# A change to a kernel

A Trainium2 kernel in raw Bass. Each change is traced through the code before it is run; then its result is given, and at the end why.

## The inputs

From the reference program:

~~~python
kernel_name = 'mk_perceiver_d1_seqx_r2_171e0f'
~~~

The reference program's inputs, by name, type and shape:

~~~text
x: float32 [16, 64, 512]
ctx_1024: float32 [16, 1601, 512]
L0_xattn_Wq: float32 [512, 512]
L0_xattn_Wk: float32 [512, 512]
L0_xattn_Wv: float32 [512, 512]
L0_xattn_Wp: float32 [512, 512]
L0_xattn_bp: float32 [512]
L0_attn_Wq: float32 [512, 512]
L0_attn_bq: float32 [512]
L0_attn_Wk: float32 [512, 512]
L0_attn_bk: float32 [512]
L0_attn_Wv: float32 [512, 512]
L0_attn_bv: float32 [512]
L0_attn_Wo: float32 [512, 512]
L0_attn_bo: float32 [512]
L0_ffn_W_fc: float32 [2048, 512]
L0_ffn_W_proj: float32 [512, 2048]
~~~

## The kernel

This version passes the check below. Parts that the changes do not touch are left out, as marked.

~~~python
import numpy as np
import concourse.bass as bass
from concourse import mybir
from contextlib import ExitStack
F32 = mybir.dt.float32
F32R = mybir.dt.float32r
ALU = mybir.AluOpType
ACT = mybir.ActivationFunctionType
AX = mybir.AxisListType
B, N, M, D = 16, 64, 1601, 512
H, DH = 16, 32
FF = 2048
P = 128
DC = D // P
MP = M + M % 2
TOK = B * N
TT = TOK // P
# ... lines 18 to 23 left out
NBLK = H * DH // P
HB = P // DH
HQ = HB * N
# ... lines 27 to 30 left out
STORED = (B - 1) * N
# ... lines 32 to 34 left out
assert PLACES % RING == 0
ACT_N = KEYS + JT // 2
DVE_N = JT - JT // 2
TREE_N = 7
# ... lines 39 to 44 stand in the diff
    return P if t < JT - 1 else JL
def place(unit):
    return unit if unit < KEYS else unit + 1
def before_in_ring(unit):
# ... lines 49 to 69 left out
def three_passes(pe, out, left, right):
    for c in range(DC):
        for n, (a, b) in enumerate(((0, 0), (1, 0), (0, 1))):
            mm = pe.matmul(out, left(a, c), right(b, c),
                           start=(c == 0 and n == 0), stop=(c == DC - 1 and n == 2))
    return mm
def reached(eng, sem, count):
    if isinstance(count, int) and count <= 0:
        return
    eng.wait_ge(sem, count)
# ... lines 80 to 84 left out
class Context:
    def __init__(self, nc, ctx):
        self.raw = ctx.enter_context(nc.sbuf_tensor("y_raw", [P, DC * MP], F32))
        self.parts = ctx.enter_context(nc.sbuf_tensor("y_parts", [P, 2, DC, MP], F32R))
        self.keep = ctx.enter_context(nc.sbuf_tensor("w_keep", [P, 2, DC, D], F32R))
        raw = self.raw
        parts = self.parts[:].rearrange("p s c m -> p s (c m)")
        self.rows = raw[:, 0:DC * TOK]
        self.w_raw = raw[:, DC * TOK:DC * TOK + DC * D].rearrange("p (c e) -> p c e", c=DC)
        self.att = parts[:, :, 0:DC * TOK].rearrange("p s (c t) -> p s c t", c=DC)
        side = BY_QUARTER[-1] + TILES_LEFT * P
        assert side + D <= MP and 2 * D <= side
        self.w_side = [self.parts[:, :, :, at:at + D] for at in (side, 0, D)]
    def outputs(self, s, q):
        return self.parts[:, s, :, BY_QUARTER[q]:BY_QUARTER[q] + tiles_of(q) * P]
    def attended(self, s, c, t):
        at = BY_QUARTER[t // TILES] + t % TILES * P
        return self.parts[:, s, c, at:at + P]
# ... lines 103 to 108 left out
class Shared:
    def __init__(self, nc, ctx, context):
        sb = lambda n, s, d=F32: ctx.enter_context(nc.sbuf_tensor(n, s, d))
        sem = lambda n: ctx.enter_context(nc.semaphore(n))
        self.wk_s, self.wv_s = context.keep, sb("wv_s", [P, 2, DC, D], F32R)
        self.k_sb = sb("k_sb", [P, 2, MK])
        self.context = context
        self.y_in = [sem(f"y_in{q}") for q in range(KC)]
        self.y_hi_ok, self.y_lo_ok = sem("y_hi_ok"), sem("y_lo_ok")
        self.q_out = sem("q_out")
def prologue(nc, x, yT, wq, wk, wv, q_dram, sh, ident, ones):
    ctx = ExitStack()
    with ctx:
        sb = lambda n, s, d=F32: ctx.enter_context(nc.sbuf_tensor(n, s, d))
        sem = lambda n: ctx.enter_context(nc.semaphore(n))
        HALF = TT // 2
# ... lines 125 to 129 left out
        xnT = sb("p_xnT", [P, DC, TOK])
# ... lines 131 to 136 left out
        x_in, wq_in = [sem("p_x_in0"), sem("p_x_in1")], sem("p_wq_in")
        w_in = [sem("p_wk_in"), sem("p_wv_in")]
        ident_ok, ln_step, root_ok, xn_ok = sem("p_ident"), sem("p_ln_step"), sem("p_root"), sem("p_xn")
        xt_ps, xt_ok, q_ps, q_ok = sem("p_xt_ps"), sem("p_xt_ok"), sem("p_q_ps"), sem("p_q_ok")
        w_hi = sem("p_w_hi")
        block = ctx.enter_context(nc.Block())
        @block.sync
        def _(sp):
            for half in range(2):
                at = slice(half * HALF * P, (half + 1) * HALF * P)
                sp.dma_start(x_rows[:, half * HALF:(half + 1) * HALF],
                             x[at].rearrange("(t p) d -> p t d", p=P)).then_inc(x_in[half], 16)
            sp.dma_start(wq_sb[:], wq.rearrange("(c p) e -> p c e", p=P)).then_inc(wq_in, 16)
            for q in range(KC):
                at, w = kchunk(q)
                sp.dma_start(y.raw[:, DC * at:DC * (at + w)], yT[0, :, DC * at:DC * (at + w)]).then_inc(sh.y_in[q], 16)
            for n, w in enumerate((wk, wv)):
                sp.dma_start(wraw[:, n], w.rearrange("(c p) e -> p c e", p=P)).then_inc(w_in[n], 16)
            for i in range(NBLK):
                sp.wait_ge(q_ok, 2 * i + 2)
                sp.dma_start(q_dram[:, i, :], qs[:, i]).then_inc(sh.q_out, 16)
        @block.gpsimd
        def _(pool):
            pool.memset(ident[:], 0.0).then_inc(ident_ok, 1)
# ... lines 161 to 166 left out
        def _(dve):
            for t in range(TT):
                if t % HALF == 0:
                    dve.wait_ge(x_in[t // HALF], 16)
# ... lines 171 to 184 left out
            dve.tensor_scalar(ve[:, 3, :], ve[:, 4, :], -0.5, 1.5, ALU.mult, ALU.add).then_inc(ln_step, 1)
# ... lines 186 to 188 left out
            for t in range(TT):
                dve.tensor_scalar(x_rows[:, t, :], x_rows[:, t, :], mv[:, t, 0:1], ve[:, 4, t:t + 1],
                                  ALU.subtract, ALU.mult).then_inc(xn_ok, 1)
            for q in range(KC):
                dve.wait_ge(sh.y_hi_ok, q + 1)
                dve.tensor_tensor(y.part(1, q), y.quarter(q), y.part(0, q).bitcast(F32),
                                  ALU.subtract).then_inc(sh.y_lo_ok, 1)
            for n, dst in enumerate((sh.wk_s, sh.wv_s)):
                dve.wait_ge(w_hi, n + 1)
                dve.tensor_tensor(dst[:, 1], wraw[:, n], dst[:, 0].bitcast(F32), ALU.subtract)
        @block.scalar
        def _(act):
            act.wait_ge(ln_step, 2 * TT + 1)
            act.activation(ve[:, 1, :], ve[:, 0, :], ACT.Sqrt).then_inc(root_ok, 1)
            for t in range(TT):
                act.wait_ge(xt_ps, t + 1)
                act.activation(xnT[:, :, t * P:(t + 1) * P],
                               ps[t % 4][:].rearrange("p (c q) -> p c q", c=DC), ACT.Copy).then_inc(xt_ok, 1)
            def weights(n):
                act.wait_ge(w_in[n], 16)
                act.activation((sh.wk_s, sh.wv_s)[n][:, 0], wraw[:, n], ACT.Copy).then_inc(w_hi, 1)
            def high(q):
                act.wait_ge(sh.y_in[q], 16)
                act.activation(y.part(0, q), y.quarter(q), ACT.Copy).then_inc(sh.y_hi_ok, 1)
# ... lines 213 to 221 left out
        def _(pe):
            pe.wait_ge(ident_ok, 2)
            for t in range(TT):
# ... lines 225 to 227 left out
                for c in range(DC):
                    mm = pe.transpose(ps[t % 4][:, c * P:(c + 1) * P], x_rows[:, t, c * P:(c + 1) * P], ident[:])
# ... lines 230 to 232 left out
            for n in range(NQ):
                i, half = n // 2, n % 2
                if n >= 4:
                    pe.wait_ge(q_ok, n - 3)
                for c in range(DC):
# ... lines 238 to 244 stand in the diff
        sem = lambda n: ctx.enter_context(nc.semaphore(n))
        y, k_sb = sh.context, sh.k_sb
        y_in, y_hi_ok, y_lo_ok = sh.y_in, sh.y_hi_ok, sh.y_lo_ok
        v_sb = sb("v_sb", [P, JT, D])
        q_sb = sb("q_sb", [P, NBLK, N])
        prob = sb("prob", [P, NBLK, JT, HQ])
        fold = sb("fold", [P, NBLK + 1, HQ])
        peak_rows = sb("peak_rows", [P, HQ])
        peak = sb("peak", [P, 2])
        rec = sb("rec", [P, N])
        o_sb = sb("o_sb", [P, NBLK, N])
        ring = [ctx.enter_context(nc.psum_tensor(f"ring{i}", [P, 512], F32)) for i in range(RING)]
        s_ps = ctx.enter_context(nc.psum_tensor("s_ps", [P, HB, 512], F32))
        small_ps = ctx.enter_context(nc.psum_tensor("small_ps", [P, 512], F32))
        turned, spread = small_ps[:, 0:HQ], small_ps[:, HQ:2 * HQ]
        full, act_out, dve_out = sem("ring_full"), sem("ring_act_out"), sem("ring_dve_out")
        q_in, s_full, s_out = sem("q_in"), sem("s_full"), sem("s_out")
        tree, turn_ok, peak_ok = sem("tree"), sem("turn_ok"), sem("peak_ok")
        spread_ok, row_ok, sub_ok, exp_ok = sem("spread_ok"), sem("row_ok"), sem("sub_ok"), sem("exp_ok")
# ... lines 264 to 269 stand in the diff
        def bank(unit):
            return ring[place(unit) % RING]
        def last_bank(i):
            return ring[i] if i < RING else small_ps
# ... lines 274 to 276 left out
        def row(n):
# ... lines 278 to 288 left out
        def _(sp):
            def load(batch, q):
                at, w = kchunk(q)
                sp.dma_start(y.raw[:, DC * at:DC * (at + w)],
                             yT[bass.ds(batch, 1), :, DC * at:DC * (at + w)].rearrange("a p m -> (a p) m")
                             ).then_inc(y_in[q], 16)
            def load_q(batch):
                sp.dma_start(q_sb[:], q_dram[:, :, bass.ds(batch * N, N)]).then_inc(q_in, 16)
            def store(batch):
                sp.wait_ge(o_out, NBLK * (batch + 1))
                sp.dma_start(o_dram[:, :, bass.ds(batch * N, N)], o_sb[:]).then_inc(o_stored, 16)
            sp.wait_ge(sh.q_out, 16 * NBLK)
            load_q(0)
            with sp.Fori(0, B - 1) as b:
                for q in range(KC):
                    sp.wait_ge(y_lo_ok, KC * b + q + 1)
                    load(b + 1, q)
                sp.wait_ge(s_full, 2 * NBLK * (b + 1))
                load_q(b + 1)
                store(b)
            sp.wait_ge(y_lo_ok, KC * B)
            sp.dma_start(y.w_raw, wp.rearrange("(c p) e -> p c e", p=P)).then_inc(wp_in, 16)
            sp.wait_ge(o_stored, 16 * (B - 1))
# ... lines 312 to 317 stand in the diff
                done, at = len(PIECES) * (NBLK * b + i), SUMS * (NBLK * b + i)
                acc = fold[:, i, :]
                pool.wait_ge(turn_ok, NBLK * b + i + 1)
                pool.wait_ge(exp_ok, done + 1)
                pool.tensor_tensor(acc, prob[:, i, 0, :], prob[:, i, 1, :], ALU.add).then_inc(sum_step, 1)
                for t in range(2, JT):
# ... lines 324 to 327 left out
                    pool.tensor_tensor(acc[0:m], acc[0:m], prob[0:m, i, t, :], ALU.add).then_inc(sum_step, 1)
            with pool.Fori(0, B) as b:
# ... lines 330 to 332 left out
        def _(act):
            def key(b, i, c):
                if c == 0:
                    reached(act, s_full, 2 * NBLK * b + 2 * i - 2)
                at, w = kchunk(c)
                unit = KC * i + c
                act.wait_ge(full, UNITS * b + unit + 1)
                act.activation(k_sb[:, i % 2, at:at + w], bank(unit)[:, 0:w], ACT.Copy).then_inc(act_out, 1)
            def value(b, t):
                if t == 1:
                    reached(act, pv_ok, NBLK * b)
                act.wait_ge(full, UNITS * b + KEYS + t + 1)
                act.activation(v_sb[:, t, :], bank(KEYS + t)[:], ACT.Copy).then_inc(act_out, 1)
            def score(b, i, h):
                a, z = half_tiles(h)
                if h == 0:
                    reached(act, pv_ok, NBLK * b + i + 1 - NBLK)
                act.wait_ge(s_full, 2 * NBLK * b + 2 * i + h + 1)
                act.activation(prob[:, i, a:z, :].rearrange("p t (g q) -> p t g q", g=HB),
                               s_ps[:, :, 0:(z - a) * N].rearrange("p g (t q) -> p t g q", q=N),
                               ACT.Copy).then_inc(s_out, 1)
# ... lines 354 to 359 left out
            def high(b, q):
                act.wait_ge(y_in[q], 16 * (b + 1))
                act.wait_ge(full, UNITS * (b - 1) + KEYS + LAST_V[q] + 1)
                act.activation(y.part(0, q), y.quarter(q), ACT.Copy).then_inc(y_hi_ok, 1)
            def gather(q):
                act.wait_ge(o_back[q], 16)
                act.wait_ge(full, UNITS * (B - 1) + KEYS + LAST_V[q] + 1)
# ... lines 367 to 384 left out
            def values_phase(b, more):
# ... lines 386 to 395 left out
                else:
                    act.wait_ge(wp_in, 16)
                    act.activation(y.keep[:, 0], y.w_raw, ACT.Copy).then_inc(wp_hi, 1)
# ... lines 399 to 425 left out
            act.wait_ge(o_out, NBLK * B)
            act.activation(last_part(0), o_sb[:], ACT.Copy).then_inc(out_hi, 1)
        @block.vector
        def _(dve):
            def value(b, t):
                if t == 0:
                    reached(dve, pv_ok, NBLK * b)
                m = jtile(t)
                dve.wait_ge(full, UNITS * b + KEYS + t + 1)
                dve.tensor_copy(v_sb[0:m, t, :], bank(KEYS + t)[0:m, :]).then_inc(dve_out, 1)
            def wide(i):
                return fold[:, i::NBLK - i, :]
            def largest(b, i, h):
                at = TREE_N * (NBLK * b + i)
                if h == 0:
                    reached(dve, pv_ok, NBLK * b + i + 1 - NBLK)
                    dve.wait_ge(s_out, 2 * NBLK * b + 2 * i + 1)
                    dve.tensor_tensor(wide(i), prob[:, i, 0:2, :], prob[:, i, 2:4, :], ALU.max).then_inc(tree, 1)
                    dve.wait_ge(tree, at + 1)
                    dve.tensor_tensor(wide(i), wide(i), prob[:, i, 4:6, :], ALU.max).then_inc(tree, 1)
                    return
                dve.wait_ge(s_out, 2 * NBLK * b + 2 * i + 2)
                for n, t in enumerate((6, 8, 10)):
                    dve.wait_ge(tree, at + 2 + n)
                    dve.tensor_tensor(wide(i), wide(i), prob[:, i, t:t + 2, :], ALU.max).then_inc(tree, 1)
# ... lines 451 to 460 left out
            def subtract(b, i):
                dve.wait_ge(row_ok, NBLK * b + i + 1)
                for n in range(len(PIECES)):
                    dve.tensor_tensor(piece(i, n), piece(i, n), row(n), ALU.subtract).then_inc(sub_ok, 1)
            def output(b, i, at=small_ps, share=rec[:]):
# ... lines 466 to 468 left out
                dve.wait_ge(rec_ok, block + 1)
                if i == 0:
                    reached(dve, o_stored, 16 * b)
                dve.tensor_tensor(o_sb[:, i, :], at[:, 0:N], share, ALU.mult).then_inc(o_out, 1)
# ... lines 473 to 479 stand in the diff
                                  ALU.subtract).then_inc(y_lo_ok, 1)
            def keys_phase(b, past):
                if past:
# ... lines 483 to 487 left out
                for i in (1, 2):
                    peaks(b, i - 1)
                    largest(b, i, 0)
                    subtract(b, i - 1)
# ... lines 492 to 494 left out
            def values_phase(b, more):
# ... lines 496 to 498 left out
                subtract(b, 2)
# ... lines 500 to 506 left out
                subtract(b, 3)
                value(b, 8)
                if more:
# ... lines 510 to 516 stand in the diff
                else:
                    gather(0)
                value(b, 12)
                if more:
# ... lines 521 to 525 left out
            with dve.Fori(1, B - 1) as b:
                keys_phase(b, True)
                values_phase(b, True)
            keys_phase(B - 1, True)
            values_phase(B - 1, False)
            output(B - 1, 0, last_bank(0), q_sb[:, 0, :])
            gather(2)
            output(B - 1, 1, last_bank(1), q_sb[:, 1, :])
            output(B - 1, 2, last_bank(2), q_sb[:, 2, :])
            output(B - 1, 3, last_bank(3), q_sb[:, 3, :])
            dve.wait_ge(out_hi, len(BY_QUARTER) + 1)
            dve.tensor_tensor(last_part(1), o_sb[:], last_part(0).bitcast(F32), ALU.subtract)
        @block.tensor
        def _(pe):
            def emptied(b, unit):
# ... lines 541 to 543 left out
                if u >= KEYS and (u - KEYS) % 2 == 0:
                    reached(pe, dve_out, DVE_N * b + (u - KEYS) // 2 + 1)
                elif u >= KEYS:
                    reached(pe, act_out, ACT_N * b + KEYS + (u - KEYS) // 2 + 1)
                else:
                    reached(pe, act_out, ACT_N * b + u + 1)
            def keys(b, i, c):
# ... lines 551 to 555 left out
                three_passes(pe, bank(unit)[:, 0:w], lambda s, d: sh.wk_s[:, s, d, i * P:(i + 1) * P],
                             lambda s, d: y.parts[:, s, d, at:at + w]).then_inc(full, 1)
            def values(b, t):
                m = jtile(t)
                emptied(b, KEYS + t)
                three_passes(pe, bank(KEYS + t)[0:m, :], lambda s, d: y.parts[:, s, d, t * P:t * P + m],
                             lambda s, d: sh.wv_s[:, s, d, :]).then_inc(full, 1)
            def scores(b, i, h):
# ... lines 564 to 569 left out
                for t in range(a, z):
                    for g in range(HB):
                        rows = slice(g * DH, (g + 1) * DH)
# ... lines 573 to 577 left out
            def turn(b, i):
# ... lines 579 to 591 left out
            def weigh(b, i, at=small_ps):
                block = NBLK * b + i
                if i == 0:
                    pe.wait_ge(act_out, ACT_N * (b + 1))
                    pe.wait_ge(dve_out, DVE_N * (b + 1))
                pe.wait_ge(exp_ok, len(PIECES) * (block + 1))
                for t in range(JT):
                    m = jtile(t)
                    for g in range(HB):
                        pe.matmul(at[g * DH:(g + 1) * DH, 0:N], v_sb[0:m, t, (HB * i + g) * DH:(HB * i + g + 1) * DH],
                                  prob[0:m, i, t, g * N:(g + 1) * N], start=(t == 0), stop=(t == JT - 1))
                pe.wait_ge(sum_step, SUMS * (block + 1))
                for g in range(HB):
                    mm = pe.matmul(at[g * DH:(g + 1) * DH, N:2 * N], ones[:, 0:DH], fold[:, i, g * N:(g + 1) * N],
                                   start=True, stop=True)
                mm.then_inc(pv_ok, 1)
            def batch(b, past):
# ... lines 609 to 620 left out
                if past:
                    small_output(b - 1, 0)
                    weigh(b - 1, 1)
                keys(b, 1, 3)
                for i in (2, 3):
# ... lines 626 to 630 left out
                    turn(b, i - 2)
# ... lines 632 to 636 left out
                    if past:
                        small_rows(b, i - 2)
                        weigh(b - 1, i)
# ... lines 640 to 646 left out
                turn(b, 2)
# ... lines 648 to 651 left out
                    values(b, t)
                small_rows(b, 2)
                turn(b, 3)
                values(b, 6)
# ... lines 656 to 671 stand in the diff
        self.product, self.turn = product, turn
        self.xn = rows.rearrange("p (t d) -> p t d", t=TT)
        self.stats, self.mv, self.ve = sb("stats", [P, TT, 6]), sb("mv", [P, TT, 2]), sb("ve", [P, 5, TT])
        self.biased, self.added, self.step, self.var_ok, self.root_ok = (
# ... lines 676 to 682 stand in the diff
    def pe_turn(self, pe, tiles):
        for t in tiles:
            pe.wait_ge(self.xn_ok, t + 1)
            if t >= 4:
                pe.wait_ge(self.lo_ok, t - 3)
            for c in range(DC):
                mm = pe.transpose(self.turn[t % 4][:, c * P:(c + 1) * P], self.xn[:, t, c * P:(c + 1) * P],
                                  self.ident[:])
            mm.then_inc(self.turned, 1)
    def act_root(self, act, half):
        at = slice(half * self.HALF, (half + 1) * self.HALF)
        act.wait_ge(self.var_ok, half + 1)
        act.activation(self.ve[:, 1, at], self.ve[:, 0, at], ACT.Sqrt).then_inc(self.root_ok, 1)
    def act_high(self, act, tiles):
        for t in tiles:
            act.wait_ge(self.turned, t + 1)
            act.activation(self.xnT[:, 0, :, t * P:(t + 1) * P],
                           self.turn[t % 4].rearrange("p (c q) -> p c q", c=DC), ACT.Copy).then_inc(self.hi_ok, 1)
    def dve_low(self, dve, tiles):
        for t in tiles:
            dve.wait_ge(self.hi_ok, t + 1)
            dve.tensor_tensor(self.xnT[:, 1, :, t * P:(t + 1) * P],
                              self.turn[t % 4].rearrange("p (c q) -> p c q", c=DC),
                              self.xnT[:, 0, :, t * P:(t + 1) * P].bitcast(F32), ALU.subtract).then_inc(self.lo_ok, 1)
    def dve_add(self, dve, tiles):
# ... lines 708 to 714 stand in the diff
            self.n += 1
    def dve_norm(self, dve, half):
        mv, ve, step = self.mv, self.ve, self.step
        tiles = range(half * self.HALF, (half + 1) * self.HALF)
        at = slice(half * self.HALF, (half + 1) * self.HALF)
# ... lines 720 to 733 left out
        dve.tensor_scalar(ve[:, 3, at], ve[:, 4, at], -0.5, 1.5, ALU.mult, ALU.add).then_inc(step, 1)
        self.n += 1
        dve.wait_ge(step, self.n)
        dve.tensor_tensor(ve[:, 4, at], ve[:, 2, at], ve[:, 3, at], ALU.mult).then_inc(step, 1)
        self.n += 1
        dve.wait_ge(step, self.n)
        for t in tiles:
            dve.tensor_scalar(self.xn[:, t, :], self.x[:, t, :], mv[:, t, 0:1], ve[:, 4, t:t + 1],
                              ALU.subtract, ALU.mult).then_inc(self.xn_ok, 1)
def attention_and_feed_forward(nc, x, bp, attn_w, attn_b, wo, bo, alibi, w_ffn, context, x_sb, xnT, ident, out):
    CHAIN = 3
    FB = FF // P
    STEPS, BETA = 5, 0.9
    GROUPS = [range(0, 4), range(4, 6), range(6, 8)]
    LAST_TILES = GROUPS[-1]
    BANKS = [(0, 1, 2, 3), (0, 1), (2, 3)]
    ALL = len(GROUPS) * FB
# ... lines 751 to 753 left out
    RAW, WIDE, OWN, HELD, AS, HS, HB = 3, 6, 5, 13, 2, 3, 4
# ... lines 755 to 757 left out
    HALF = OutputAndNorm.HALF
    AHEAD = 2
    EARLY = 1
    QK = 2 * NBLK * 2
    ctx = ExitStack()
    with ctx:
        sb = lambda n, s, d=F32: ctx.enter_context(nc.sbuf_tensor(n, s, d))
# ... lines 765 to 778 stand in the diff
            sa = lambda n, s, d=F32: attn.enter_context(nc.sbuf_tensor(n, s, d))
            qT, kT = sa("qT", [P, NBLK, TOK]), sa("kT", [P, NBLK, TOK])
            al_sb = sa("al_sb", [P, 4, 4 * N])
            w_qk = sa("aw_raw", [P, 2, DC, D])
# ... lines 783 to 787 left out
        bp_row, bo_row = bias_rows[:, 0:D], bias_rows[:, D:2 * D]
        w_raw, w_s = [w_qk[:, 0], w_qk[:, 1], context.w_raw], context.w_side
        v_sb = context.rows.rearrange("p (t d) -> p t d", t=TT)
        v_sw = w_qk[:].rearrange("p a c e -> p (a c) e")
        pT = context.w_raw.rearrange("p c e -> p (c e)").rearrange("p (k j b n) -> p k j b n", k=2, j=H // 2, b=2)
        att = xnT
        relu, sq = context.w_raw[:, 0:2], context.w_raw[:, 2:4]
# ... lines 795 to 801 stand in the diff
        wo_in, wo_hi, wo_lo, al_in = sem("wo_in"), sem("wo_hi"), sem("wo_lo"), sem("al_in")
        sw_in = [sem(f"sa_sw_in{n}") for n in range(TT // 2)]
        s_full, s_out, max_ok, sub_ok, exp_ok = sem("sa_s_full"), sem("sa_s_out"), sem("sa_max"), sem("sa_sub"), sem("sa_exp")
        sum_ok, rec_ok, pr_ok = sem("sa_sum"), sem("sa_rec"), sem("sa_pr")
        turned, pT_ok, pv_ok, o_hi, o_lo = (sem("sa_turned"), sem("sa_pT"), sem("sa_pv"), sem("sa_o_hi"), sem("sa_o_lo"))
        w_in = [sem(f"f_w_in{n}") for n in range(RAW)]
        w_hi, w_lo, h_full, relu_ok, sq_ok, h_hi, h_lo = (sem("f_w_hi"), sem("f_w_lo"), sem("f_h_full"), sem("f_relu"),
                                                          sem("f_sq"), sem("f_h_hi"), sem("f_h_lo"))
        y_part, y_out, spike, done, stored = (sem("f_y_part"), sem("f_y_out"), sem("f_spike"), sem("f_done"),
                                              sem("f_stored"))
        last_first = sem("f_last_first")
        block = ctx.enter_context(nc.Block())
        def att_tile(a, c, t):
            return att[:, a, c, t * P:(t + 1) * P]
        def turn_bank(t, n):
            bank = t_bank if t < 5 else wide[2 * ((t - 5) % 2) + n]
# ... lines 818 to 820 left out
        def qk_bank(u):
            return wide[u % 4] if u < 8 else t_bank if u == 9 else ring
        def v_bank(t):
            return t_bank if t == 1 else ring
# ... lines 825 to 828 left out
        def place_of(load):
            slot = load % HELD
            if slot < WIDE:
                return context.parts[:].rearrange("p s c m -> p s (c m)")[:, :, slot * 2 * D:(slot + 1) * 2 * D]
# ... lines 833 to 835 left out
            return context.keep[:].rearrange("p s c e -> p s (c e)")[:, :, at:at + 2 * D]
# ... lines 837 to 840 left out
        def _(sp):
            def swapped(pair):
                at = slice(2 * pair, 2 * pair + 2)
                sp.wait_ge(v_out, 2 * pair + 2)
# ... lines 845 to 860 stand in the diff
                swapped(pair)
            sp.wait_ge(s_full, TT)
            for n in range(LOADS):
                if n >= RAW:
                    sp.wait_ge(w_lo, n - RAW + 1)
                sp.dma_start(f_raw[:, n % RAW, :], w_ffn[n % FB]).then_inc(w_in[n % RAW], 16)
            for t in range(TT):
                sp.wait_ge(done, t + 1)
                sp.dma_start(out[t * P:(t + 1) * P, :], x_sb[:, t, :]).then_inc(stored, 16)
            sp.wait_ge(stored, 16 * TT)
        @block.gpsimd
        def _(pool):
            def subtract(t):
                k = t % CHAIN
                pool.wait_ge(max_ok, t + 1)
                pool.tensor_tensor(sc[:, k], sc[:, k], small[:, k, 0, :].unsqueeze(2).broadcast_to((P, H, N)),
                                   ALU.subtract).then_inc(sub_ok, 1)
            def divide(t):
                k = t % CHAIN
                pool.wait_ge(rec_ok, t + 1)
                pool.tensor_tensor(sc[:, k], sc[:, k], small[:, k, 2, :].unsqueeze(2).broadcast_to((P, H, N)),
# ... lines 882 to 890 stand in the diff
                pool.tensor_tensor(x_sb[:, t, :], x_sb[:, t, :], bo_row, ALU.add).then_inc(so.biased, 1)
            subtract(0)
            subtract(1)
            divide(0)
            subtract(2)
            divide(1)
            divide(2)
            subtract(3)
            divide(3)
            subtract(4)
            subtract(5)
            divide(4)
            divide(5)
            subtract(6)
            divide(6)
            subtract(7)
            divide(7)
            for n in range(LOADS):
                w = place_of(n)
                pool.wait_ge(w_hi, n + 1)
                pool.tensor_tensor(w[:, 1], f_raw[:, n % RAW, :], w[:, 0].bitcast(F32), ALU.subtract).then_inc(w_lo, 1)
        @block.scalar
        def _(act):
            def attention_weights(n):
                act.wait_ge(aw_in[n], 16)
                act.activation(w_s[n][:, 0], w_raw[n], ACT.Copy).then_inc(aw_hi, 1)
# ... lines 917 to 924 left out
            def copy(t, n):
                if n == 0:
                    reached(act, pv_ok, t - 1)
# ... lines 928 to 944 left out
                if n >= HS:
                    act.wait_ge(y_part, n - HS + 1)
                act.activation(h_s[:, n % HS, 0, 0:w], sq[:, n % AS, 0:w], ACT.Copy).then_inc(h_hi, 1)
            co.act_root(act, 0)
# ... lines 949 to 955 stand in the diff
                qk(u)
            co.act_high(act, range(HALF, TT))
            attention_weights(2)
            for u in range(4, 8):
                qk(u)
            act.wait_ge(wo_in, 16)
            act.activation(context.keep[:, 0], context.w_raw, ACT.Copy).then_inc(wo_hi, 1)
# ... lines 963 to 1010 left out
            for n in range(ALL + 1):
                if n == EARLY:
                    so.act_high(act, range(HALF, TT))
                if n < ALL:
# ... lines 1015 to 1018 left out
                    act.activation(relu[:, n % AS, 0:w], h_ps[n % HB][:, 0:w], ACT.Relu).then_inc(relu_ok, 1)
# ... lines 1020 to 1030 left out
        def _(dve):
            def attention_weights(n):
                dve.wait_ge(aw_hi, n + 1)
                dve.tensor_tensor(w_s[n][:, 1], w_raw[n], w_s[n][:, 0].bitcast(F32), ALU.subtract).then_inc(aw_lo, 1)
            def value(t):
                dve.wait_ge(v_full, t + 1)
                dve.tensor_tensor(v_sb[:, t, :], v_bank(t), bv_sb[:], ALU.add).then_inc(v_out, 1)
            def soft(t):
# ... lines 1039 to 1042 left out
                elif t == CHAIN - 1:
                    dve.wait_ge(so.biased, TT)
                dve.scalar_tensor_tensor(sc[:, k].rearrange("p (g i) n -> p g (i n)", g=4), s_ps[:, :, 0:4 * N],
                                         SCALE, al_sb[:], ALU.mult, ALU.add).then_inc(s_out, 1)
                dve.wait_ge(s_out, t + 1)
                dve.tensor_reduce(small[:, k, 0, :], sc[:, k], AX.X, ALU.max).then_inc(max_ok, 1)
            def normal(t):
                k = t % CHAIN
                dve.wait_ge(exp_ok, t + 1)
                dve.tensor_reduce(small[:, k, 1, :], sc[:, k], AX.X, ALU.add).then_inc(sum_ok, 1)
                dve.wait_ge(sum_ok, t + 1)
                dve.reciprocal(small[:, k, 2, :], small[:, k, 1, :]).then_inc(rec_ok, 1)
            def low(t):
                dve.wait_ge(o_hi, t + 1)
                for a in range(2):
                    dst = att[:, :, a::2, t * P:(t + 1) * P].rearrange("p s i (b q) -> p s b i q", b=2)
                    ins = dve.tensor_tensor(dst[:, 1], o_ps[:, a], dst[:, 0].bitcast(F32), ALU.subtract)
                ins.then_inc(o_lo, 1)
            def neuron(t, k, y, total):
                if k == 0:
                    return dve.tensor_scalar(total, y, LEVELS[0], None, ALU.is_gt)
                if k == STEPS:
                    return dve.scalar_tensor_tensor(x_sb[:, t, :], total, 1.0 / STEPS, x_sb[:, t, :],
                                                    ALU.mult, ALU.add)
                return dve.scalar_tensor_tensor(total, y, LEVELS[k], total, ALU.is_gt, ALU.add)
# ... lines 1068 to 1080 left out
            def square(n):
# ... lines 1082 to 1085 left out
                dve.scalar_tensor_tensor(sq[:, n % AS, 0:w], h_ps[n % HB][:, 0:w], 0.0, relu[:, n % AS, 0:w],
                                         ALU.max, ALU.mult).then_inc(sq_ok, 1)
            def hidden_low(n):
                w = tokens(n)[1]
                dve.wait_ge(h_hi, n + 1)
                dve.tensor_tensor(h_s[:, n % HS, 1, 0:w], sq[:, n % AS, 0:w], h_s[:, n % HS, 0, 0:w].bitcast(F32),
                                  ALU.subtract).then_inc(h_lo, 1)
            co.dve_add(dve, range(HALF))
# ... lines 1094 to 1102 stand in the diff
            attention_weights(2)
            dve.wait_ge(bv_in, 16)
            dve.wait_ge(al_in, 16)
            value(0)
# ... lines 1107 to 1110 left out
            dve.tensor_tensor(context.keep[:, 1], context.w_raw, context.keep[:, 0].bitcast(F32),
                              ALU.subtract).then_inc(wo_lo, 1)
# ... lines 1113 to 1135 left out
            so.dve_add(dve, range(0, 1))
            low(4)
            so.dve_add(dve, range(1, 2))
            normal(7)
            low(5)
            so.dve_add(dve, range(2, 3))
            low(6)
            so.dve_add(dve, range(3, 4))
# ... lines 1144 to 1183 left out
        def _(pe):
            def cross_out(tiles):
                for t in tiles:
                    if t >= 4:
                        pe.wait_ge(co.added, t - 3)
                    co.pe_product(pe, t, context.attended, context.keep)
            def qk(u):
                half, n, i = qk_unit(u)
                pe.wait_ge(aw_lo, n + 1)
                pe.wait_ge(co.lo_ok, HALF * (half + 1))
                if u < 4:
                    pe.wait_ge(co.added, HALF + u + 1)
# ... lines 1196 to 1203 left out
                three_passes(pe, qk_bank(u), lambda a, c: w_s[n][:, a, c, i * P:(i + 1) * P],
                             lambda a, c: xnT[:, a, c, half * 512:(half + 1) * 512]).then_inc(qk_full, 1)
            def value(t):
                pe.wait_ge(aw_lo, 3)
                if t < 2:
                    pe.wait_ge(co.lo_ok, TT)
# ... lines 1210 to 1215 left out
            def scores(t):
                if t % HALF == 0:
                    pe.wait_ge(qk_out, 8 * (t // HALF + 1))
                reached(pe, s_out, t)
                for i in range(4):
                    for g in range(4):
                        rows = slice(g * DH, (g + 1) * DH)
# ... lines 1223 to 1227 left out
            def transposes(t, n):
# ... lines 1229 to 1234 left out
                elif t < 7:
                    pe.wait_ge(s_out, TT)
# ... lines 1237 to 1244 left out
            def weigh(t):
                if t % 2 == 0:
                    pe.wait_ge(sw_in[t // 2], 32)
                pe.wait_ge(pT_ok, 2 * t + 2)
                reached(pe, o_lo, t)
                for pair in range(2):
                    for b in range(2):
                        for a in range(2):
                            rows, i = slice(a * N, (a + 1) * N), 2 * pair + a
                            for g in range(4):
                                v = v_sb if a == b else v_sw
                                mm = pe.matmul(o_ps[g * DH:(g + 1) * DH, a, b, pair, :],
                                               v[rows, t, (4 * i + g) * DH:(4 * i + g + 1) * DH],
                                               pT[rows, t % 2, 2 * g + pair, b, :], start=True, stop=True)
                mm.then_inc(pv_ok, 1)
            def self_out(t):
# ... lines 1261 to 1270 left out
                so.pe_product(pe, t, att_tile, context.keep)
            def hidden(n):
                at, w = tokens(n)
                pe.wait_ge(w_lo, load_of(n) + 1)
                if n >= HB:
                    pe.wait_ge(sq_ok, n - HB + 1)
                elif n >= 1:
                    pe.wait_ge(so.added, TT - HB + n + 1)
                if n == 0 or n == FB:
                    pe.wait_ge(so.lo_ok, TT if n else HALF)
                fc = place_of(load_of(n)).rearrange("p s (m c f) -> p s m c f", m=2, c=DC)
                three_passes(pe, h_ps[n % HB][:, 0:w], lambda a, c: fc[:, a, 0, c, :],
                             lambda a, c: xnT[:, a, c, at]).then_inc(h_full, 1)
            def project(n):
# ... lines 1285 to 1290 left out
                for k, bank in enumerate(BANKS[group]):
                    for m, (a, b) in enumerate(((0, 0), (1, 0), (0, 1))):
                        mm = pe.matmul(y_ps[bank], h_s[:, n % HS, a, k * P:(k + 1) * P],
                                       place_of(load_of(n))[:, b, D:2 * D],
                                       start=(f == 0 and m == 0), stop=(f == FB - 1 and m == 2))
# ... lines 1296 to 1304 stand in the diff
            for u in range(4, 8):
                qk(u)
            value(0)
            scores(0)
# ... lines 1309 to 1319 left out
            weigh(0)
# ... lines 1321 to 1324 left out
            weigh(1)
# ... lines 1326 to 1333 left out
            weigh(2)
# ... lines 1335 to 1339 left out
            weigh(3)
# ... lines 1341 to 1345 left out
            weigh(4)
# ... lines 1347 to 1349 left out
            weigh(5)
# ... lines 1351 to 1353 left out
            weigh(6)
# ... lines 1355 to 1358 left out
            weigh(7)
            self_out(5)
            so.pe_turn(pe, range(HALF))
            self_out(6)
            self_out(7)
            for n in range(ALL + AHEAD):
                if n < ALL:
                    hidden(n)
                if n == EARLY:
                    so.pe_turn(pe, range(HALF, TT))
                if n >= AHEAD:
                    project(n - AHEAD)
def perceiver(nc, x, yT, xwq, xwk, xwv, xwp, xbp, awq, abq, awk, abk, awv, abv, awo, abo, w_ffn, alibi,
              out, q_dram, o_dram):
    ctx = ExitStack()
    with ctx:
        sb = lambda n, s, d=F32: ctx.enter_context(nc.sbuf_tensor(n, s, d))
        ident, ones = sb("ident", [P, P]), sb("ones", [P, P])
        context = Context(nc, ctx)
# ... lines 1378 to 1384 stand in the diff
                                   xnT, ident, out)
def kernel(x, ctx_1024, L0_xattn_Wq, L0_xattn_Wk, L0_xattn_Wv, L0_xattn_Wp, L0_xattn_bp, L0_attn_Wq, L0_attn_bq,
           L0_attn_Wk, L0_attn_bk, L0_attn_Wv, L0_attn_bv, L0_attn_Wo, L0_attn_bo, L0_ffn_W_fc, L0_ffn_W_proj):
    import concourse.bacc as bacc
    from concourse.bass_utils import run_bass_kernel_spmd
    y = np.zeros((B, D, MP), np.float32)
    y[:, :, :M] = np.asarray(ctx_1024).transpose(0, 2, 1)
    y = y.reshape(B, DC, P, MP).transpose(0, 2, 1, 3)
    quarters = [y[:, :, :, at:at + w].reshape(B, P, DC * w) for at, w in map(kchunk, range(KC))]
    fc = np.asarray(L0_ffn_W_fc).reshape(FF // P, P, DC, P).transpose(0, 3, 2, 1).reshape(FF // P, P, D)
# ... lines 1395 to 1398 left out
    def turn(w):
# ... lines 1400 to 1402 left out
    arrays = {
        "x": np.asarray(x).reshape(TOK, D), "yT": np.concatenate(quarters, axis=2),
        "xwq": L0_xattn_Wq, "xwk": L0_xattn_Wk, "xwv": L0_xattn_Wv, "xwp": L0_xattn_Wp, "xbp": L0_xattn_bp,
        "awq": turn(L0_attn_Wq), "abq": columns(L0_attn_bq), "awk": turn(L0_attn_Wk), "abk": columns(L0_attn_bk),
        "awv": turn(L0_attn_Wv), "abv": L0_attn_bv, "awo": turn(L0_attn_Wo), "abo": L0_attn_bo,
        "w_ffn": np.stack([fc, proj], axis=2).reshape(FF // P, P, 2 * D), "alibi": bias,
# ... lines 1409 to 1415 left out
    q_dram = nc.dram_tensor("q_scratch", (P, NBLK, TOK), F32, kind="Internal").ap()
    o_dram = nc.dram_tensor("o_scratch", (P, NBLK, STORED), F32, kind="Internal").ap()
    perceiver(nc, **given, out=out, q_dram=q_dram, o_dram=o_dram)
    result = run_bass_kernel_spmd(nc, [arrays], core_ids=[0])
    return result.results[0]["out"].reshape(B, N, D)
~~~

## The check

Each version is built for the chip and then run in the instruction-level simulator with its race detector on. The run must end, and the outputs must be finite and agree with the reference within bounds. A version can fail by a data race, a semaphore race, a deadlock, NaN or inf, wrong values, a read of memory that it has not written, or a refusal by the build. The simulator fills memory that was never written with NaN and refuses most reads of bytes that still belong to an earlier tile.

## Change 1, to the kernel above

~~~diff
--- before.py
+++ after.py
@@ -39,6 +39,7 @@
 PIECES = ((0, 4), (4, 8), (8, JT))
 SUMS = JT - 1
 LAST_V = (3, 6, 9, JT - 1)
+AHEAD_OUT = 2
 def kchunk(c):
     return c * KW, KW if c < KC - 1 else KWL
 def jtile(t):
@@ -238,7 +239,7 @@
                     mm = pe.matmul(ps[n % 4][:], wq_sb[:, c, i * P:(i + 1) * P],
                                    xnT[:, c, half * 512:half * 512 + 512], start=(c == 0), stop=(c == DC - 1))
                 mm.then_inc(q_ps, 1)
-def cross_attention(nc, yT, q_dram, o_dram, wp, sh, ident, ones):
+def cross_attention(nc, x, yT, q_dram, o_dram, wp, sh, ident, ones):
     ctx = ExitStack()
     with ctx:
         sb = lambda n, s, d=F32: ctx.enter_context(nc.sbuf_tensor(n, s, d))
@@ -264,6 +265,7 @@
         sum_step, pv_ok, rec_ok, o_out, o_stored = (sem("sum_step"), sem("pv_ok"), sem("rec_ok"), sem("o_out"),
                                                     sem("o_stored"))
         wp_in, out_hi, wp_hi = sem("wp_in"), sem("out_hi"), sem("wp_hi")
+        wp_lo, out_lo, x_in = sem("wp_lo"), sem("out_lo"), sem("x_early")
         o_back = [sem(f"o_back{q}") for q in range(len(BY_QUARTER))]
         o_raw = y.rows.rearrange("p (c t) -> p c t", c=DC)
         block = ctx.enter_context(nc.Block())
@@ -312,6 +314,9 @@
             for q in range(len(BY_QUARTER)):
                 at = stored(q)
                 sp.dma_start(o_raw[:, :, at], o_dram[:, :, at]).then_inc(o_back[q], 16)
+            sp.wait_ge(wp_lo, 1)
+            sp.dma_start(y.w_raw, x[0:DC * P].rearrange("(t p) d -> p t d", p=P)).then_inc(x_in, 16)
+            sp.wait_ge(x_in, 16)
         @block.gpsimd
         def _(pool):
             def totals(b, i):
@@ -473,7 +478,7 @@
             def gather(q):
                 dve.wait_ge(out_hi, q + 1)
                 dve.tensor_tensor(stored_part(1, q), o_raw[:, :, stored(q)], stored_part(0, q).bitcast(F32),
-                                  ALU.subtract)
+                                  ALU.subtract).then_inc(out_lo, 1)
             def low(b, q):
                 dve.wait_ge(y_hi_ok, KC * b + q + 1)
                 dve.tensor_tensor(y.part(1, q), y.quarter(q), y.part(0, q).bitcast(F32),
@@ -510,7 +515,8 @@
                     low(b + 1, 1)
                 else:
                     dve.wait_ge(wp_hi, 1)
-                    dve.tensor_tensor(y.keep[:, 1], y.w_raw, y.keep[:, 0].bitcast(F32), ALU.subtract)
+                    dve.tensor_tensor(y.keep[:, 1], y.w_raw, y.keep[:, 0].bitcast(F32),
+                                      ALU.subtract).then_inc(wp_lo, 1)
                 value(b, 10)
                 if more:
                     low(b + 1, 2)
@@ -656,16 +662,25 @@
                 spread_peaks(b, 3)
                 for t in range(7, JT):
                     values(b, t)
+            def out_ahead(t):
+                pe.wait_ge(wp_lo, 1)
+                pe.wait_ge(out_lo, 1)
+                pe.wait_ge(s_out, 2 * NBLK * B)
+                three_passes(pe, s_ps[:, t, :], lambda s, d: y.attended(s, d, t), lambda s, d: y.keep[:, s, d, :])
             batch(0, False)
             with pe.Fori(1, B - 1) as b:
                 batch(b, True)
             batch(B - 1, True)
+            out_ahead(0)
             small_rows(B - 1, 3)
-            for i in range(NBLK):
-                weigh(B - 1, i, last_bank(i))
+            weigh(B - 1, 0, last_bank(0))
+            weigh(B - 1, 1, last_bank(1))
+            weigh(B - 1, 2, last_bank(2))
+            weigh(B - 1, 3, last_bank(3))
+            out_ahead(1)
 class OutputAndNorm:
     HALF = TT // 2
-    def __init__(self, nc, ctx, tag, x, xnT, rows, ident, product, turn):
+    def __init__(self, nc, ctx, tag, x, xnT, rows, ident, product, turn, there=0):
         sb = lambda n, s, d=F32: ctx.enter_context(nc.sbuf_tensor(f"{tag}_{n}", s, d))
         sem = lambda n: ctx.enter_context(nc.semaphore(f"{tag}_{n}"))
         self.x, self.xnT, self.ident = x, xnT, ident
@@ -676,7 +691,7 @@
             sem("biased"), sem("added"), sem("step"), sem("var"), sem("root"))
         self.xn_ok, self.full, self.turned, self.hi_ok, self.lo_ok = (
             sem("xn_ok"), sem("full"), sem("turned"), sem("hi_ok"), sem("lo_ok"))
-        self.n = 0
+        self.n, self.there = 0, there
     def pe_product(self, pe, t, attended, w):
         three_passes(pe, self.product[t], lambda a, c: attended(a, c, t),
                      lambda a, c: w[:, a, c, :]).then_inc(self.full, 1)
@@ -708,7 +723,7 @@
         x = self.x
         for t in tiles:
             dve.wait_ge(self.biased, t + 1)
-            dve.wait_ge(self.full, t + 1)
+            reached(dve, self.full, t + 1 - self.there)
             dve.tensor_tensor(x[:, t, :], self.product[t], x[:, t, :], ALU.add).then_inc(self.added, 1)
             dve.wait_ge(self.added, t + 1)
             dve.bn_stats(self.stats[:, t, :], x[:, t, :]).then_inc(self.step, 1)
@@ -765,14 +780,14 @@
         sem = lambda n: ctx.enter_context(nc.semaphore(n))
         bv_sb, b_col = sb("bv_sb", [P, D]), sb("b_col", [P, 2, NBLK])
         small = sb("sa_small", [P, CHAIN, 3, H])
-        s_ps = ctx.enter_context(nc.psum_tensor("wide_banks", [P, 4, 512], F32))
         t_bank = ctx.enter_context(nc.psum_tensor("t_bank", [P, 512], F32))[:]
         o_banks = ctx.enter_context(nc.psum_tensor("o_banks", [P, 2, 512], F32))
+        s_ps = ctx.enter_context(nc.psum_tensor("wide_banks", [P, 4, 512], F32))
         ring = ctx.enter_context(nc.psum_tensor("ring_bank", [P, 512], F32))[:]
         wide = [s_ps[:, n, :] for n in range(4)]
         o_bank = [o_banks[:, n, :] for n in range(2)]
         o_ps = o_banks[:, :, 0:4 * N].rearrange("p a (b i q) -> p a b i q", b=2, i=2)
-        co = OutputAndNorm(nc, ctx, "co", x_sb, xnT, context.rows, ident, wide + wide, [t_bank] + o_bank + [ring])
+        co = OutputAndNorm(nc, ctx, "co", x_sb, xnT, context.rows, ident, wide + wide, [t_bank] + o_bank + [ring], AHEAD_OUT)
         so = OutputAndNorm(nc, ctx, "so", x_sb, xnT, context.rows, ident,
                            [ring] * HALF + [t_bank, ring, t_bank, o_bank[0]], wide)
         with ExitStack() as attn:
@@ -795,7 +810,7 @@
         y_sb = context.rows.rearrange("p (t d) -> p t d", t=TT)
         acc = y_sb[:, len(GROUPS[0]):]
         y_ps, h_ps = wide, [o_bank[1], ring, t_bank, o_bank[0]]
-        x_in, bp_in, bo_in, b_in, bv_in = [sem(f"x_in{n}") for n in range(4)], sem("bp_in"), sem("bo_in"), sem("b_in"), sem("bv_in")
+        x_in, bp_in, bo_in, b_in, bv_in = [sem(f"x_in{n}") for n in range(TT // 2)], sem("bp_in"), sem("bo_in"), sem("b_in"), sem("bv_in")
         aw_in = [sem(f"aw_in{n}") for n in range(3)]
         aw_hi, aw_lo, qk_full, qk_out, v_full, v_out = (sem("aw_hi"), sem("aw_lo"), sem("qk_full"), sem("qk_out"),
                                                         sem("v_full"), sem("v_out"))
@@ -845,16 +860,18 @@
                 sp.dma_start(v_sw[0:N, at, :], v_sb[N:P, at, :]).then_inc(sw_in[pair], 16)
                 sp.dma_start(v_sw[N:P, at, :], v_sb[0:N, at, :]).then_inc(sw_in[pair], 16)
             sp.dma_start(bp_row, bp.rearrange("(a d) -> a d", a=1).broadcast_to((P, D))).then_inc(bp_in, 16)
-            for n in range(4):
+            for n in range(2, 4):
                 sp.dma_start(x_sb[:, 2 * n:2 * n + 2], x[2 * n * P:(2 * n + 2) * P].rearrange(
                     "(t p) d -> p t d", p=P)).then_inc(x_in[n], 16)
-            for n, w in enumerate(attn_w):
-                sp.dma_start(w_raw[n], w.rearrange("(c p) e -> p c e", p=P)).then_inc(aw_in[n], 16)
+            for n in range(2):
+                sp.dma_start(w_raw[n], attn_w[n].rearrange("(c p) e -> p c e", p=P)).then_inc(aw_in[n], 16)
             for n, b in enumerate(attn_b[:2]):
                 sp.dma_start(b_col[:, n, :], b).then_inc(b_in, 16)
             sp.dma_start(bv_sb[:], attn_b[2].rearrange("(a d) -> a d", a=1).broadcast_to((P, D))).then_inc(bv_in, 16)
             sp.dma_start(al_sb[:].rearrange("p g k -> p (g k)"), alibi.broadcast_to((P, H * N))).then_inc(al_in, 16)
             sp.dma_start(bo_row, bo.rearrange("(a d) -> a d", a=1).broadcast_to((P, D))).then_inc(bo_in, 16)
+            sp.wait_ge(co.biased, HALF)
+            sp.dma_start(w_raw[2], attn_w[2].rearrange("(c p) e -> p c e", p=P)).then_inc(aw_in[2], 16)
             sp.wait_ge(aw_lo, 3)
             sp.dma_start(context.w_raw, wo.rearrange("(c p) e -> p c e", p=P)).then_inc(wo_in, 16)
             for pair in range(TT // 2):
@@ -882,9 +899,10 @@
                                    ALU.mult).then_inc(pr_ok, 1)
             pool.wait_ge(bp_in, 16)
             for t in range(TT):
-                if t % 2 == 0:
+                if t in (HALF, HALF + 2):
                     pool.wait_ge(x_in[t // 2], 16)
-                pool.tensor_tensor(x_sb[:, t, :], x_sb[:, t, :], bp_row, ALU.add).then_inc(co.biased, 1)
+                row = context.w_raw[:, t, :] if t < HALF else x_sb[:, t, :]
+                pool.tensor_tensor(x_sb[:, t, :], row, bp_row, ALU.add).then_inc(co.biased, 1)
             pool.wait_ge(bo_in, 16)
             for t in range(TT):
                 pool.wait_ge(co.xn_ok, t + 1)
@@ -949,7 +967,7 @@
             attention_weights(0)
             co.act_high(act, range(HALF))
             co.act_root(act, 1)
-            act.wait_ge(co.full, TT)
+            act.wait_ge(co.full, TT - AHEAD_OUT)
             attention_weights(1)
             act.wait_ge(b_in, 32)
             for u in range(4):
@@ -1094,9 +1112,8 @@
             co.dve_norm(dve, 0)
             co.dve_add(dve, range(HALF, HALF + 1))
             attention_weights(0)
-            co.dve_add(dve, range(HALF + 1, TT - 2))
             co.dve_low(dve, range(HALF))
-            co.dve_add(dve, range(TT - 2, TT))
+            co.dve_add(dve, range(HALF + 1, TT))
             co.dve_norm(dve, 1)
             attention_weights(1)
             co.dve_low(dve, range(HALF, TT))
@@ -1296,9 +1313,9 @@
                     if n == ALL - 1 and k == 0:
                         mm.then_inc(last_first, 1)
                 mm.then_inc(y_part, 1)
-            cross_out(range(TT - 2))
+            cross_out(range(AHEAD_OUT, TT - 1))
             co.pe_turn(pe, range(HALF))
-            cross_out(range(TT - 2, TT))
+            cross_out(range(TT - 1, TT))
             for u in range(4):
                 qk(u)
             co.pe_turn(pe, range(HALF, TT))
@@ -1378,7 +1395,7 @@
         with ExitStack() as first:
             sh = Shared(nc, first, context)
             prologue(nc, x, yT, xwq, xwk, xwv, q_dram, sh, ident, ones)
-            cross_attention(nc, yT, q_dram, o_dram, xwp, sh, ident, ones)
+            cross_attention(nc, x, yT, q_dram, o_dram, xwp, sh, ident, ones)
         x_sb = sb("x_sb", [P, TT, D])
         xnT = sb("xnT", [P, 2, DC, TOK], F32R)
         attention_and_feed_forward(nc, x, xbp, (awq, awk, awv), (abq, abk, abv), awo, abo, alibi, w_ffn, context, x_sb,
~~~

### Trace

1. Hunks in order.
- a. New constant `AHEAD_OUT = 2`.
- b. `cross_attention` takes `x`.
- c. New semaphores `wp_lo`, `out_lo`, `x_early`.
- d. SP waits `wp_lo`, loads x rows 0..511 into `y.w_raw`, waits `x_in` 16.
- e. DVE `gather` increments `out_lo`.
- f. The DVE write of `y.keep[:, 1]` increments `wp_lo`.
- g. PE `out_ahead(0)` and `out_ahead(1)` write `s_ps[:, t, :]` from `y.attended` and `y.keep`; the `weigh` loop is unrolled.
- h. `OutputAndNorm` gets `there`; `dve_add` waits `full >= t + 1 - there`.
- i. In the last block `wide_banks` is allocated after `t_bank` and `o_banks`; `co` gets `there=2`.
- j. `x_in` count written as `TT // 2`.
- k. SP loads x pairs 2, 3 only; the load of `w_raw[2]` moves behind `co.biased >= HALF`.
- l. Pool reads tiles 0..3 from `context.w_raw`.
- m. ACT waits `co.full >= 6`.
- n. DVE order: `dve_low(0..3)` now precedes `dve_add(5..7)`.
- o. PE: `cross_out(2..6)`, `pe_turn(0..3)`, `cross_out(7)`.
- p. Call site.

2. Constants. TOK = 1024, TT = 8, HALF = 4, DC = 4, NBLK = 4, HB = 4. `TT // 2` = 4, so hunk j changes nothing. `last_bank(i)` returns `ring[i] if i < RING else small_ps`. PSUM has 8 banks: RING + 4 (`s_ps`) + 1 (`small_ps`) ≤ 8 gives RING ≤ 3. The line defining RING is left out; hunk i fits RING = 3.

3. Hunk d. Can the x load overwrite Wp in `w_raw` too early? Readers are the ACT copy (increments `wp_hi`) and the DVE subtract, which waits `wp_hi` and now increments `wp_lo`. `sp.wait_ge(wp_lo, 1)` covers both. `w_raw` is raw columns 4096..6143 and `o_raw` is columns 0..4095, so the `o_back` loads are disjoint. Shape [128, 4, 512] matches on both sides. `sp.wait_ge(x_in, 16)` holds the block open until the data lands.

4. Could `wp_lo` or `out_lo` deadlock in `cross_attention`? Each comes from DVE's last `values_phase`: `wp_lo` once, `out_lo` first at `gather(0)`. PE waits for them after `batch(B - 1, True)`, by which time every `full` increment is issued. `gather(0)` needs `out_hi` 1 from ACT's `gather(0)`, which waits `o_back[0]` and `full`. `o_back` needs `o_stored` 16·15, the outputs of batch 14, weighed inside `batch(15, True)`. DVE's printed order is `subtract(b, 3)`, `value(b, 8)`, the `wp_lo` write, `value(b, 10)`, then `gather(0)`. `subtract(15, 3)` waits `row_ok >= 64`.

5. Who gives `row_ok` 64? PE now runs `out_ahead(0)` before `small_rows(B - 1, 3)`, so the question is whether `small_rows` feeds `row_ok`. The semaphore chain is `turn_ok`, `peak_ok`, `spread_ok`, `row_ok`, `sub_ok`. In `batch`, `small_rows(b, 2)` comes before `turn(b, 3)`, and `spread_peaks(b, 3)` is issued inside `batch`. So the spread for block 3 is made before `out_ahead(0)`. The pattern `small_rows(b, i - 2)` then `weigh(b - 1, i)`, both using `small_ps`, reads as a wait that `small_ps` rows were taken out, a consumer of `row_ok`. The bodies of `small_rows` and of ACT's row copy are left out. On the printed lines no cycle forms.

6. `out_ahead` reads. Tile t reads `parts` at `BY_QUARTER[t // TILES] + t % TILES * P`. The high part of quarter 0 is ordered through `out_hi` into DVE's `gather(0)`, and `out_lo >= 1` covers both parts. `keep[:, 0]` is ordered through `wp_hi` into `wp_lo`. Tile 1 lies in quarter 0 if TILES ≥ 2; that definition is left out. Eight tiles over quarters of about 400 columns allow three tiles each, and `gather(2)` is the last printed. Tokens 0..255 are batches 0..3, stored long before. `out_lo` has a single producing engine, so value 1 is always `gather(0)`.

7. `out_ahead` writes. `s_ps` was last read by ACT's `score`, counted in `s_out`, two per block: 2·4·16 = 128. `pe.wait_ge(s_out, 2 * NBLK * B)` closes that. `weigh` uses `ring` and `small_ps`, other banks. The first pass carries `start=True` over all 128 partitions and 512 columns, one bank each.

8. The products are written under the name `s_ps` in the `cross_attention` context, which closes. The last block reads them in `co.dve_add` for t = 0, 1 as `self.product[t]` = `wide[0]`, `wide[1]` of the new tensor `wide_banks`. With `there = 2`, `reached` gets counts -1 and 0 and waits on nothing. Addresses: ring 0..2, `s_ps` 3..6, `small_ps` 7; new order `t_bank` 0, `o_banks` 1..2, `wide_banks` 3..6, `ring_bank` 7. So banks 3 and 4 coincide physically if allocation is in order.

9. Who writes `wide_banks[:, 0]` under that name before the first read? `cross_out(range(2, 7))`: t = 2 writes `wide[2]`, t = 3 `wide[3]`, t = 4 `wide[0]` only after `co.added >= 1`, which is the increment of the read itself. So the DVE `tensor_tensor(x[:, 0, :], self.product[0], ...)` reads bank 3 with no write by `wide_banks` before it; the last writer is `s_ps`. The simulator refuses most reads of bytes that still belong to an earlier tile. The SBUF hand-overs of this kernel go through `Context` tensors that live across blocks, and `w_raw` in hunk l is such a tensor; no PSUM tensor lives across blocks. This read happens on every schedule, as DVE's first add in the block.

10. Remaining counts. `co.full` now reaches 6: tile t gives t − 1, matching `t + 1 - there`; ACT's wait for 6 covers all products before `w_side[1]` is overwritten. Pool: t = 4 waits `x_in[2]`, t = 6 waits `x_in[3]`. `w_raw[2]` is `context.w_raw`, and its load waits `co.biased >= 4`, after the four reads. `x_in[0..1]` stay unused.

11. Hunks n, o for deadlock. DVE: add 0..3, norm 0, add 4, weights 0, low 0..3, add 5..7. PE: t = 4, 5, 6 need `added` 1, 2, 3; `pe_turn(0..3)` needs `xn_ok` from norm 0; t = 7 needs `added` 4. `dve_low` needs `hi_ok`, from ACT after `turned`. ACT's `co.full >= 6` comes after `act_root(1)`, which needs norm 1 after add 7; all reachable. `wide[1]`, `wide[2]`, `wide[3]` are rewritten after `added` 2, 3, 4, the reads of tiles 1, 2, 3. No cycle.

12. Weighing. The waits and counts close on the printed lines, with step 5 resting partly on omitted bodies. The certain fault is step 9: `co.dve_add` at t = 0 reads `wide_banks` bytes written only as `s_ps`. The forecast is a refused read of memory still holding another tensor's data; a pass would need the simulator to accept this PSUM hand-over across contexts.

Verdict before the run: it reads memory that it has not written, or goes out of bounds (chance of passing: 30 in 100).

### Result

The version read memory that it had not written, or went out of bounds.

~~~text
RuntimeError: Attempt to read data for psum tensor wide_banks (id: 12) accessed memory that's potentially conflicting with
  - s_ps (line 258, 
~~~

## Why change 1 failed

Another version passed the same check. Against the failing version:

~~~diff
--- before.py
+++ after.py
@@ -239,7 +239,7 @@
                     mm = pe.matmul(ps[n % 4][:], wq_sb[:, c, i * P:(i + 1) * P],
                                    xnT[:, c, half * 512:half * 512 + 512], start=(c == 0), stop=(c == DC - 1))
                 mm.then_inc(q_ps, 1)
-def cross_attention(nc, x, yT, q_dram, o_dram, wp, sh, ident, ones):
+def cross_attention(nc, x, yT, q_dram, o_dram, wp, sh, ident, ones, s_ps):
     ctx = ExitStack()
     with ctx:
         sb = lambda n, s, d=F32: ctx.enter_context(nc.sbuf_tensor(n, s, d))
@@ -255,7 +255,6 @@
         rec = sb("rec", [P, N])
         o_sb = sb("o_sb", [P, NBLK, N])
         ring = [ctx.enter_context(nc.psum_tensor(f"ring{i}", [P, 512], F32)) for i in range(RING)]
-        s_ps = ctx.enter_context(nc.psum_tensor("s_ps", [P, HB, 512], F32))
         small_ps = ctx.enter_context(nc.psum_tensor("small_ps", [P, 512], F32))
         turned, spread = small_ps[:, 0:HQ], small_ps[:, HQ:2 * HQ]
         full, act_out, dve_out = sem("ring_full"), sem("ring_act_out"), sem("ring_dve_out")
@@ -755,7 +754,7 @@
         for t in tiles:
             dve.tensor_scalar(self.xn[:, t, :], self.x[:, t, :], mv[:, t, 0:1], ve[:, 4, t:t + 1],
                               ALU.subtract, ALU.mult).then_inc(self.xn_ok, 1)
-def attention_and_feed_forward(nc, x, bp, attn_w, attn_b, wo, bo, alibi, w_ffn, context, x_sb, xnT, ident, out):
+def attention_and_feed_forward(nc, x, bp, attn_w, attn_b, wo, bo, alibi, w_ffn, context, x_sb, xnT, ident, out, s_ps):
     CHAIN = 3
     FB = FF // P
     STEPS, BETA = 5, 0.9
@@ -782,7 +781,6 @@
         small = sb("sa_small", [P, CHAIN, 3, H])
         t_bank = ctx.enter_context(nc.psum_tensor("t_bank", [P, 512], F32))[:]
         o_banks = ctx.enter_context(nc.psum_tensor("o_banks", [P, 2, 512], F32))
-        s_ps = ctx.enter_context(nc.psum_tensor("wide_banks", [P, 4, 512], F32))
         ring = ctx.enter_context(nc.psum_tensor("ring_bank", [P, 512], F32))[:]
         wide = [s_ps[:, n, :] for n in range(4)]
         o_bank = [o_banks[:, n, :] for n in range(2)]
@@ -1392,14 +1390,15 @@
         sb = lambda n, s, d=F32: ctx.enter_context(nc.sbuf_tensor(n, s, d))
         ident, ones = sb("ident", [P, P]), sb("ones", [P, P])
         context = Context(nc, ctx)
+        s_ps = ctx.enter_context(nc.psum_tensor("s_ps", [P, HB, 512], F32))
         with ExitStack() as first:
             sh = Shared(nc, first, context)
             prologue(nc, x, yT, xwq, xwk, xwv, q_dram, sh, ident, ones)
-            cross_attention(nc, x, yT, q_dram, o_dram, xwp, sh, ident, ones)
+            cross_attention(nc, x, yT, q_dram, o_dram, xwp, sh, ident, ones, s_ps)
         x_sb = sb("x_sb", [P, TT, D])
         xnT = sb("xnT", [P, 2, DC, TOK], F32R)
         attention_and_feed_forward(nc, x, xbp, (awq, awk, awv), (abq, abk, abv), awo, abo, alibi, w_ffn, context, x_sb,
-                                   xnT, ident, out)
+                                   xnT, ident, out, s_ps)
 def kernel(x, ctx_1024, L0_xattn_Wq, L0_xattn_Wk, L0_xattn_Wv, L0_xattn_Wp, L0_xattn_bp, L0_attn_Wq, L0_attn_bq,
            L0_attn_Wk, L0_attn_bk, L0_attn_Wv, L0_attn_bv, L0_attn_Wo, L0_attn_bo, L0_ffn_W_fc, L0_ffn_W_proj):
     import concourse.bacc as bacc
~~~

`out_ahead(0)` and `out_ahead(1)` write the output products of tiles 0 and 1 into `s_ps[:, t, :]`. `s_ps` is released when `cross_attention` ends, and the last block allocates a new tensor, `wide_banks`. `cross_out(range(AHEAD_OUT, TT - 1))` starts at tile 2, and tile 4 writes `wide[0]` only after `co.added` reaches 1. So `co.dve_add` reads `self.product[0]`, which is `wide[0]`, while its bytes were last written as `s_ps`. The message names both tensors but no instruction; tile 0 is likely the read refused.

The rule is the checker's, as the message shows: most reads under a new tensor of bytes written under an earlier one are refused. Before the change, `cross_out(range(TT - 2))` wrote `wide[0]` and `wide[1]` first.

The repair allocates `s_ps` once in `perceiver`, passes it to both functions and drops `wide_banks`. That is a cure, since writer and reader share one tensor and one address.

Likely only the checker objects (not run). The Trainium skill, "PSUM — Partial Sum Buffer", says nothing resets PSUM data within a process. With RING = 3, both blocks allocate three banks, then four, then one, so in-order placement makes the tensors coincide. RING and the placement are not printed.

The trace in hindsight. The forecast was right, and by the real cause. Step 9 decided it: nothing writes `wide[0]` as `wide_banks` before `co.dve_add` reads it. One side remark there is false: "The SBUF hand-overs of this kernel go through `Context` tensors"; `wv_s` passes through `Shared`, and `ident` and `ones` through `perceiver`. The counts hold on recount: `s_out` 128, `co.full` 6, `w_raw` columns 4096..6143.

Steps 2 and 8 inferred RING = 3 and in-order banks; the message confirms overlap, not bank numbers. Steps 5 and 6 guessed at `small_rows` and TILES; the passing version keeps those lines, which settles both for the simulator. Step 12's doubt is settled: the hand-over is refused.

To carry over. When a change moves a computation into an earlier block and leaves its result in PSUM for a later block, check that the writer and the first reader use the same tensor, allocated in a scope that spans both. Reordering allocations so that addresses match does not satisfy the checker.
